# A change to a kernel

A Trainium2 kernel in Tile. Each change is traced through the code before it is run; then its result is given, and at the end why.

## The inputs

The reference program's inputs, by name, type and shape:

~~~text
x: float32 [16, 256, 32, 32]
L0_conv_w_proj: float32 [256, 768]
L0_conv_b_proj: float32 [768]
L0_conv_w_out: float32 [256, 256]
L0_conv_b_out: float32 [256]
L1_conv_gn1_w: float32 [256]
L1_conv_gn1_b: float32 [256]
L1_conv_gn2_w: float32 [256]
L1_conv_gn2_b: float32 [256]
L1_conv_qkv_w: float32 [768, 256]
L1_conv_proj_w: float32 [256, 256]
L1_conv_proj_b: float32 [256]
L1_conv_phys_bias: float32 [1, 8, 1, 1]
L1_conv_mlp_w1: float32 [1024, 256]
L1_conv_mlp_b1: float32 [1024]
L1_conv_mlp_w2: float32 [256, 1024]
L1_conv_mlp_b2: float32 [256]
~~~

## The kernel

This version passes the check below. Parts that the changes do not touch are left out, as marked.

~~~python
from contextlib import ExitStack
import concourse.bass as bass
import concourse.tile as tile
from concourse import mybir
from concourse.masks import make_identity
from concourse._compat import with_exitstack
F32 = mybir.dt.float32
I32 = mybir.dt.int32
AF = mybir.ActivationFunctionType
ALU = mybir.AluOpType
AX = mybir.AxisListType
P = 128
GROUPS = 32
EPS = 1e-5
HEADS0, D0 = 4, 64
HEADS1, D1 = 8, 32
TB = 512
HALF = P // 2
DEN_MAX = 1e25
DEN_MIN = 1e-20
class Later:
    def __init__(self):
        self.queue = []
    def after(self, steps, fn):
        self.queue.append([steps, fn])
    def tick(self):
        due = []
        for q in self.queue:
            q[0] -= 1
        due = [q for q in self.queue if q[0] <= 0]
        self.queue = [q for q in self.queue if q[0] > 0]
        for _, fn in due:
            fn()
    def flush(self):
        while self.queue:
            self.tick()
# ... lines 37 to 58 left out
):
    nc = tc.nc
    B, C, S = x.shape
    HID = mlp_w1T.shape[1]
    CC = C // P
    SB = S // P
    NT = S // TB
    HC = HID // P
    GSZ = C // GROUPS
    const = ctx.enter_context(tc.tile_pool(name="const", bufs=1))
    wp = const.tile([P, CC, 3, HEADS0, D0], F32, name="wp")
    for t in (1, 0, 2):
        for cc in range(CC):
            (nc.gpsimd if cc else nc.scalar).dma_start(
                wp[:, cc, t],
                w_proj[cc * P : (cc + 1) * P, :].rearrange(
                    "p (h t d) -> p t h d", t=3, d=D0
                )[:, t],
            )
    bp = b_proj.rearrange("(g i t d) -> i t d g", i=2, t=3, d=D0)
    bqk = const.tile([P, 3, HEADS0 // 2], F32, name="bqk")
    for i in range(2):
        for t in range(3):
            nc.gpsimd.dma_start(bqk[i * D0 : (i + 1) * D0, t, :], bp[i, t])
    pb = const.tile([P, HEADS1], F32, name="pb")
    nc.gpsimd.dma_start(pb, phys_bias.partition_broadcast(P))
    def load_vec(v, n, name):
        t = const.tile([P, n], F32, name=name)
        nc.gpsimd.dma_start(t, v.rearrange("(c p) -> p c", p=P))
        return t
    bo = load_vec(b_out, CC, "bo")
    g1w = load_vec(gn1_w, CC, "g1w")
    g1b = load_vec(gn1_b, CC, "g1b")
    g2w = load_vec(gn2_w, CC, "g2w")
    g2b = load_vec(gn2_b, CC, "g2b")
    pjb = load_vec(proj_b, CC, "pjb")
    m1b = load_vec(mlp_b1, HC, "m1b")
    m2b = load_vec(mlp_b2, CC, "m2b")
    def load_mat(w, name):
        k, n = w.shape
        t = const.tile([P, k // P, n], F32, name=name)
        nc.scalar.dma_start(t, w.rearrange("(c p) n -> p c n", p=P))
        return t
    wo = load_mat(w_out, "wo")
    wq = load_mat(qkv_wT, "wq")
    wpj = load_mat(proj_wT, "wpj")
    w1 = load_mat(mlp_w1T, "w1")
    w2 = load_mat(mlp_w2T, "w2")
    ident = const.tile([P, P], F32, name="ident")
    make_identity(nc, ident)
    gind = const.tile([P, P // GSZ], F32, name="gind")
    nc.vector.tensor_reduce(
        gind, ident.rearrange("p (g j) -> p g j", j=GSZ), AX.X, ALU.add
    )
    gavg = const.tile([P, P // GSZ, GSZ], F32, name="gavg")
    nc.vector.tensor_scalar(
        gavg,
        gind.unsqueeze(2).to_broadcast([P, P // GSZ, GSZ]),
        1.0 / GSZ,
        None,
        ALU.mult,
    )
    gavg = gavg.rearrange("p g j -> p (g j)")
    mhalf = const.tile([P, CC], F32, name="mhalf")
    nc.gpsimd.memset(mhalf, -0.5)
    ones = const.tile([P, D0], F32, name="ones")
    nc.gpsimd.memset(ones, 1.0)
    ebias = const.tile([P, HEADS1], F32, name="ebias")
    nc.scalar.activation(ebias, pb, AF.Exp)
    eones = const.tile([P, HEADS1, D1], F32, name="eones")
    nc.vector.tensor_copy(eones, ebias.unsqueeze(2).to_broadcast([P, HEADS1, D1]))
    bvo = const.tile([P, CC], F32, name="bvo")
    in_range = const.tile([P, 1], I32, name="in_range")
    with ExitStack() as first:
        first_pass(
            first, tc, x, out,
            dict(
                wp=wp, bqk=bqk, pb=pb, bo=bo, g1w=g1w, g1b=g1b, g2w=g2w,
                g2b=g2b, pjb=pjb, m1b=m1b, m2b=m2b, wo=wo, wq=wq, wpj=wpj, w1=w1,
                w2=w2, ident=ident, gavg=gavg, mhalf=mhalf, ones=ones, eones=eones,
                bvo=bvo,
                in_range=in_range,
            ),
        )
    good = nc.values_load(in_range[0:1, 0:1], min_val=0, max_val=1)
    with tc.If(good == 0):
        with ExitStack() as again:
            general_pass(
                again, tc, x, out,
                dict(
                    wp=wp, bqk=bqk, pb=pb, bo=bo, g1w=g1w, g1b=g1b, g2w=g2w,
                    g2b=g2b, pjb=pjb, m1b=m1b, m2b=m2b, wo=wo, wq=wq, wpj=wpj, w1=w1,
                    w2=w2, ident=ident, gavg=gavg, mhalf=mhalf, b_proj=b_proj,
                ),
            )
def first_pass(ctx, tc, x, out, k):
    nc = tc.nc
    B, C, S = x.shape
    CC, SB, NT = C // P, S // P, S // TB
    HC = k["w1"].shape[2] // P
    later = Later()
    act = ctx.enter_context(tc.tile_pool(name="act", bufs=1))
    work = ctx.enter_context(tc.tile_pool(name="work", bufs=2))
    small = ctx.enter_context(tc.tile_pool(name="small", bufs=2))
    ps_s = ctx.enter_context(
        tc.tile_pool(name="ps_s", bufs=1, space=bass.MemoryType.PSUM)
    )
    ps_a = ctx.enter_context(
        tc.tile_pool(name="ps_a", bufs=1, space=bass.MemoryType.PSUM)
    )
    dram = ctx.enter_context(
        tc.tile_pool(name="dram", bufs=4, space=bass.MemoryType.DRAM)
    )
    order, kept = [0, 1, 2], set()
    def use(n):
        order.remove(n)
        order.append(n)
    def wide(name, n=None):
        if n is None:
            n = next(m for m in order if m not in kept)
        use(n)
        return ps_s.tile([P, 2, TB], F32, tag=f"s{n}", name=name)
    def bank(name, n):
        return ps_a.tile([P, TB], F32, tag=f"b{n}", name=name)
    dsum, isum = (act.tile([P, 4 * TB // P], F32, name=n) for n in ("dsum", "isum"))
    for tot in (dsum, isum):
        nc.gpsimd.memset(tot, 0.0)
    def load_x(b):
        t = act.tile([P, CC, S], F32, tag="x", name=f"x_{b}", bufs=3)
        for cc in range(CC):
            nc.sync.dma_start(t[:, cc, :], x[b, cc * P : (cc + 1) * P, :])
        return t
    cols = [P]
    def product(o, w, r, **flags):
        for c0 in range(0, P, cols[0]):
            sl = slice(c0, c0 + cols[0])
            nc.tensor.matmul(o[sl], w[:, sl], r, **flags)
    def denominators(key, d, n, waits, then):
        w = 4 * TB // P
        spread = work.tile([P, w], F32, tag="spread", name=f"sp_{key}", bufs=2)
        row = dram.tile([4 * TB // n, n], F32, tag="row", name=f"row_{key}", bufs=4)
        full = work.tile([P, CC * TB], F32, tag="full", name=f"rd_{key}", bufs=1)[:, :n]
        nc.sync.dma_start(spread, d[::32].rearrange("p (a b) -> p a b", b=w))
        def invert():
            inverse = work.tile([P, w], F32, tag="inverse", name=f"inv_{key}", bufs=2)
            tc.keep_in_program_order(nc.vector.reciprocal(inverse, spread))
            nc.sync.dma_start(row.rearrange("r (a b) -> (r a) b", b=w), inverse)
            nc.gpsimd.tensor_add(dsum, dsum, spread)
            nc.gpsimd.tensor_add(isum, isum, inverse)
            num = P * n // (4 * TB)
            for r in range(P // num):
                nc.sync.dma_start(
                    full[r * num : (r + 1) * num], row[r].partition_broadcast(num)
                )
            later.after(waits[1], lambda: then(full))
        later.after(waits[0], invert)
    def den_copy(key, den):
        d = work.tile([P, TB], F32, tag="d", name=f"d_{key}", bufs=1)
        nc.scalar.copy(d, den)
        return d
    def attention_a(b, qT, kT, v, project):
        key, D, lag = f"a_{b}", D0, 2
        items = [(t, c) for t in range(NT) for c in range(CC)]
        units = [(i, kb) for i in range(len(items)) for kb in range(SB)]
        res = act.tile([P, CC, S], F32, tag="res", name=f"res_{key}")
        accs, held, sums = {}, {}, {}
        def scores(i, kb):
# ... lines 226 to 238 left out
            e = work.tile([P, 2, TB], F32, tag="e", name=f"e_{key}_{i}_{kb}", bufs=8)
            nc.scalar.activation(e, s, AF.Exp, scale=float(D) ** -0.5)
            return i, kb, e
        def weigh(i, kb, e):
            t, c = items[i]
            if kb == 0:
                if i % 2:
                    acc = wide(f"acc_{key}_{i}", 2)
                    accs[i] = [acc[:, h, :] for h in range(2)]
                else:
                    accs[i] = [bank(f"acc_{key}_{i}_{h}", h) for h in range(2)]
            for h in range(2):
                for g in range(2):
                    nc.tensor.matmul(
                        accs[i][h][g * D : (g + 1) * D, :],
                        v[h * HALF : (h + 1) * HALF, kb, c * 2 + g],
                        e[h * HALF : (h + 1) * HALF, g, :],
                        start=(kb == 0),
                        stop=(kb == SB - 1),
                    )
            if kb == 0:
                held[i] = e
                return
            if kb == 1:
                sums[i] = work.tile([P, 2, TB], F32, tag="es", name=f"es_{key}_{i}", bufs=4)
            nc.vector.tensor_add(sums[i], held[i] if kb == 1 else sums[i], e)
            if kb == SB - 1:
                r = res[:, c, t * TB : (t + 1) * TB]
                one, two = accs.pop(i)
                nc.scalar.copy(r, one)
                nc.vector.tensor_add(r, r, two)
                if i % 2:
                    kept.discard(2)
                if c == CC - 1:
                    later.after(1, lambda: normalise(t))
        def normalise(t):
            half = TB // 2
            den = wide(f"den_{key}_{t}")[:, 0, :]
            for c in range(CC):
                for g in range(2):
                    for h in range(2):
                        j = (2 * g + h) * 32
                        nc.tensor.matmul(
                            den[j : j + 32, c * half : (c + 1) * half],
                            k["ones"][:, :32],
                            sums[t * CC + c][:, g, h * half : (h + 1) * half],
                            start=True,
                            stop=True,
                        )
            denominators(
                f"{key}_{t}", den_copy(f"{key}_{t}", den), CC * TB,
                (2, 5) if t < NT - 1 else (1, 1),
                lambda full: scale(t, full),
            )
        def scale(t, full):
            r = res[:, :, t * TB : (t + 1) * TB]
            halves = [
                y.rearrange(form, c=CC, h=2)
                for y, form in ((r, "p c (h q) -> p c h q"), (full, "p (h c q) -> p c h q"))
            ]
            tc.keep_in_program_order(nc.vector.tensor_mul(halves[0], *halves))
            later.after(1 if t < NT - 1 else 4, lambda: project(t, res))
        cols[0] = 32
        pending = []
        for n, u in enumerate(units):
            pending.append(scores(*u))
            if n == len(units) - 1:
                break
            if n >= lag:
                weigh(*pending.pop(0))
            yield
        while pending:
            weigh(*pending.pop(0))
            if not pending:
                cols[0] = P
            yield
    def attention_b(b, qT, kT, v, project):
        key, D = f"b_{b}", D1
        G = P // D
        items = [(NT - 1, 0)]
        items += [(t, 0) for t in range(NT - 1)] + [(t, 1) for t in range(NT)]
        units = [(i, kb) for i in range(len(items)) for kb in range(0, SB, 2)]
        res, sums = {}, {}
        def scores(i, kb):
            t, c = items[i]
            es = []
            for m in range(2):
                if m == 0:
                    one, two = (bank(f"s_{key}_{i}_{kb}_{n}", n) for n in range(2))
                    tiles = [None, wide(f"s_{key}_{i}_{kb}_1")]
                    outs = [one, two, tiles[1][:, 0, :], tiles[1][:, 1, :]]
                else:
                    tiles = [wide(f"s_{key}_{i}_{kb + 1}_{n}") for n in range(2)]
                    outs = [tiles[g // 2][:, g % 2, :] for g in range(G)]
                for g in range(G):
                    for h in range(0, P, HALF):
# ... lines 335 to 342 left out
                for n in range(G // 2):
                    e = work.tile(
# ... lines 345 to 353 left out
        def add(i, kb, es, block):
            if kb == 0 and block == 0:
                sums[i] = [
                    work.tile([P, 2, TB], F32, tag="es", name=f"es_{key}_{i}_{n}", bufs=4)
                    for n in range(G // 2)
                ]
                return
            for n in range(G // 2):
                d = sums[i][n]
                ins = nc.vector.tensor_add(d, es[n] if kb == 0 else d, es[2 * block + n])
                if block:
                    tc.keep_in_program_order(ins)
        def weigh(i, kb, es):
            t, c = items[i]
            acc = bank(f"acc_{key}_{i}_{kb}", 0)
            for m in range(2):
                for g in range(G):
                    nc.tensor.matmul(
                        acc[g * D : (g + 1) * D, :],
                        v[:, kb + m, c * G + g],
                        es[2 * m + g // 2][:, g % 2, :],
                        start=(m == 0),
                        stop=(m == 1),
                    )
            if t not in res:
                res[t] = act.tile(
                    [P, CC, TB], F32, tag="res1" if t == NT - 1 else "res",
                    name=f"res_{key}_{t}",
                )
            r = res[t][:, c, :]
            if kb == 0:
                nc.scalar.copy(r, acc)
            else:
                nc.vector.tensor_add(r, r, acc)
            if kb == SB - 2:
                later.after(1, lambda: normalise(i, r, i == len(items) - 1))
        def normalise(i, r, last):
            t, c = items[i]
            den = bank(f"den_{key}_{i}", 1)
            for g in range(G):
                nc.tensor.matmul(
                    den[g * D : (g + 1) * D, :],
                    k["eones"][:, c * G + g],
                    sums[i][g // 2][:, g % 2, :],
                    start=True,
                    stop=True,
                )
            denominators(
                f"{key}_{i}", den_copy(f"{key}_{i}", den), TB,
                ((3, 5) if b + 1 < B else (1, 1)) if last else (1, 1),
                lambda full: scale(i, r, last, full),
            )
        def scale(i, r, last, full):
            t, c = items[i]
            tc.keep_in_program_order(nc.vector.tensor_mul(r, r, full))
            if c == CC - 1:
                wait = (10 if b + 1 < B else 1) if last else 1
                later.after(wait, lambda: project(t, res[t]))
        cols[0] = D
        pending = None
        for u in units:
            now = scores(*u)
            add(*now, 0)
            if pending:
                weigh(*pending)
            add(*now, 1)
            pending = now
            yield
        weigh(*pending)
        yield
        cols[0] = P
    def out_proj(key, w, nk, src, bias, xs, t, stats):
        ps = wide(f"{key}_{t}")
        for co in range(CC):
            for kc in range(nk):
                product(
                    ps[:, co, :],
                    w[:, kc, co * P : (co + 1) * P],
                    src(kc),
                    start=(kc == 0),
                    stop=(kc == nk - 1),
                )
        for co in range(CC):
            y = xs[:, co, t * TB : (t + 1) * TB]
            nc.vector.scalar_tensor_tensor(
                y, ps[:, co, :], bias[:, co : co + 1], y, ALU.add, ALU.add
            )
            if stats is not None:
                nc.vector.bn_stats(stats[:, co, t, :], y)
    def group_norm(key, src, stats, gw, gb, tag, out_tile, wait):
        st = {}
        def averages(name, src):
            ps = wide(name)
            if cols[0] == P:
                product(ps[:, 0, :CC], k["gavg"], src, start=True, stop=True)
                return [(slice(0, P), ps[:, 0, :CC])]
            halves = [slice(h, h + HALF) for h in range(0, P, HALF)]
            for n, sl in enumerate(halves):
                nc.tensor.matmul(
                    ps[sl, n, :CC], k["gavg"][sl, sl], src[sl], start=True, stop=True
                )
            return [(sl, ps[sl, n, :CC]) for n, sl in enumerate(halves)]
        def means():
            mv = small.tile([P, CC, 2], F32, tag="mv", name=f"mv_{key}")
            for cc in range(CC):
                nc.vector.bn_aggr(mv[:, cc, :], stats[:, cc].rearrange("p t k -> p (t k)"))
            mean_c = small.tile([P, CC], F32, tag="mean_c", name=f"mean_c_{key}")
            nc.vector.tensor_copy(mean_c, mv[:, :, 0])
            st.update(mv=mv, mean_c=mean_c)
            later.after(wait, variances)
        def variances():
            mean = small.tile([P, CC], F32, tag="mean", name=f"mean_{key}")
            for sl, ps in averages(f"gm_{key}", st["mean_c"]):
                nc.vector.tensor_copy(mean[sl], ps)
            dv = small.tile([P, CC], F32, tag="dv", name=f"dv_{key}")
            nc.vector.tensor_sub(dv, st["mean_c"], mean)
            nc.vector.tensor_mul(dv, dv, dv)
            tv = small.tile([P, CC], F32, tag="tv", name=f"tv_{key}")
            nc.vector.tensor_add(tv, dv, st["mv"][:, :, 1])
            st.update(mean=mean, tv=tv)
            later.after(1 if cols[0] == P else 2, apply)
        def apply():
            rstd = small.tile([P, CC], F32, tag="rstd", name=f"rstd_{key}")
            for sl, ps in averages(f"gv_{key}", st["tv"]):
                nc.vector.tensor_scalar(rstd[sl], ps, EPS, None, ALU.add)
            nc.gpsimd.tensor_tensor(rstd, rstd, k["mhalf"], ALU.pow)
            a = small.tile([P, CC], F32, tag="ga", name=f"ga_{key}")
            nc.vector.tensor_mul(a, rstd, gw)
            ma = small.tile([P, CC], F32, tag="gma", name=f"gma_{key}")
            nc.vector.tensor_mul(ma, st["mean"], a)
            c = small.tile([P, CC], F32, tag="gc", name=f"gc_{key}")
            nc.vector.tensor_sub(c, gb, ma)
            y = act.tile([P, CC, S], F32, tag=tag, name=f"gn_{key}")
            out_tile.append(y)
            for t in range(NT):
                sl = slice(t * TB, (t + 1) * TB)
                for cc in range(CC):
                    nc.vector.tensor_scalar(
                        y[:, cc, sl], src[:, cc, sl],
                        a[:, cc : cc + 1], c[:, cc : cc + 1], ALU.mult, ALU.add,
                    )
        means()
    def qkv(key, D, src, weights, b_qk, v_scale, qT, kT, v_dst):
        def qk(ch, which, t):
            ps = wide(f"qk_{key}_{ch}_{which}_{t}")[:, 0]
            for cc in range(CC):
                product(
                    ps,
                    weights(cc, which)[:, ch * P : (ch + 1) * P],
                    src[:, cc, t * TB : (t + 1) * TB],
                    start=(cc == 0),
                    stop=(cc == CC - 1),
                )
            d = (kT if which else qT)[:, ch, t * TB : (t + 1) * TB]
            if b_qk is None:
                nc.scalar.copy(d, ps)
            else:
                nc.scalar.activation(
                    d, ps, AF.Identity, bias=b_qk[:, which, ch : ch + 1]
                )
        def v(n):
            ps = wide(f"v_{key}_{n}")[:, 0]
            for i in range(2):
                sb = 2 * n + i
                for cc in range(CC):
                    product(
                        ps[:, i * C : (i + 1) * C],
                        src[:, cc, sb * P : (sb + 1) * P],
                        weights(cc, 2),
                        start=(cc == 0),
                        stop=(cc == CC - 1),
                    )
            d = v_dst[:, 2 * n : 2 * n + 2]
            ps = ps.rearrange("p (b h d) -> p b h d", b=2, d=D)
            if v_scale is None:
                nc.scalar.copy(d, ps)
            else:
                nc.vector.tensor_mul(
                    d, ps, v_scale.unsqueeze(1).to_broadcast([P, 2, C // D, D])
                )
        return (
            [
                lambda ch=ch, which=which, t=t: qk(ch, which, t)
                for ch in range(CC) for which in (1, 0) for t in range(NT)
            ],
            [lambda n=n: v(n) for n in range(SB // 2)],
        )
    def qkv_0(b, xb):
        q = act.tile([P, CC, S], F32, tag="q0", name=f"q0_{b}")
        kk = act.tile([P, CC, S], F32, tag="k0", name=f"k0_{b}")
        v = act.tile([P, SB, HEADS0, D0], F32, tag="v0", name=f"v0_{b}")
        return (q, kk, v), qkv(
            f"a{b}", D0, xb,
            lambda cc, which: k["wp"][:, cc, which].rearrange("p h d -> p (h d)"),
            k["bqk"], None, q, kk, v,
        )
    def qkv_1(b, xn):
        q = act.tile([P, CC, S], F32, tag="q1", name=f"q1_{b}")
        kk = act.tile([P, CC, S], F32, tag="k1", name=f"k1_{b}")
        v = act.tile([P, SB, HEADS1, D1], F32, tag="v1", name=f"v1_{b}")
        return (q, kk, v), qkv(
            f"b{b}", D1, xn,
            lambda cc, which: k["wq"][:, cc, which * C : (which + 1) * C],
            None, k["eones"], q, kk, v,
        )
    def attention_0(b, qkv_tiles, xb, norm):
        q, kk, v = qkv_tiles
        stats = small.tile([P, CC, NT, 6], F32, tag="st0", name=f"st0_{b}", bufs=2)
        def project(t, res):
            out_proj(
                f"o{b}", k["wo"], CC,
                lambda kc: res[:, kc, t * TB : (t + 1) * TB],
                k["bvo"], xb, t, stats,
            )
            if t == NT - 1:
                norm(stats)
        return attention_a(b, q, kk, v, project)
    def attention_1(b, qkv_tiles, xb, norm):
        q, kk, v = qkv_tiles
        stats = small.tile([P, CC, NT, 6], F32, tag="st1", name=f"st1_{b}", bufs=2)
        def project(t, res):
            out_proj(
                f"j{b}", k["wpj"], CC,
                lambda kc: res[:, kc, :],
                k["pjb"], xb, t, stats,
            )
            if t == NT - 1:
                norm(stats)
        return attention_b(b, q, kk, v, project)
    def mlp(b, xb, hn):
        gs = {}
        def hidden(t, hc):
            ps = wide(f"m1_{b}_{t}_{hc}")[:, 0, :]
            for cc in range(CC):
                nc.tensor.matmul(
                    ps,
                    k["w1"][:, cc, hc * P : (hc + 1) * P],
                    hn[0][:, cc, t * TB : (t + 1) * TB],
                    start=(cc == 0),
                    stop=(cc == CC - 1),
                )
            g = work.tile([P, TB], F32, tag="g", name=f"g_{b}_{t}_{hc}", bufs=16)
            nc.scalar.activation(g, ps, AF.Gelu, bias=k["m1b"][:, hc : hc + 1])
            gs[t, hc] = g
        def reduce(t, co, half):
            n = TB // 2
            ps = wide(f"m2_{b}_{t}_{co}_{half}")[:, 0, :n]
            for hc in range(HC):
                product(
                    ps,
                    k["w2"][:, hc, co * P : (co + 1) * P],
                    gs[t, hc][:, half * n : (half + 1) * n],
                    start=(hc == 0),
                    stop=(hc == HC - 1),
                )
            y = xb[:, co, t * TB + half * n : t * TB + (half + 1) * n]
            nc.vector.scalar_tensor_tensor(
                y, ps, k["m2b"][:, co : co + 1], y, ALU.add, ALU.add
            )
            if half:
                nc.sync.dma_start(
                    out[b, co * P : (co + 1) * P, t * TB : (t + 1) * TB],
                    xb[:, co, t * TB : (t + 1) * TB],
                )
        return (
            [lambda t=t, hc=hc: hidden(t, hc) for t in range(NT) for hc in range(HC)],
            [
                lambda t=t, co=co, half=half: reduce(t, co, half)
                for t in range(NT) for co in range(CC) for half in range(2)
            ],
        )
    def run(stage, fill=None):
        for n, _ in enumerate(stage):
            pieces = fill.get(n, ()) if fill else ()
            if n > last:
                run_pieces(pieces, False)
            later.tick()
            if n <= last:
                run_pieces(pieces, False)
    def run_pieces(pieces, tick=True):
        for piece in pieces:
            piece()
            if tick:
                later.tick()
    xs = {0: load_x(0)}
    tiles0, (first_qk, first_v) = qkv_0(0, xs[0])
    run_pieces(first_qk + first_v)
    def fold_bias():
        ps = wide("bvo")[:, 0, :]
        for co in range(CC):
            for kc in range(CC):
                nc.tensor.matmul(
                    ps[:, co : co + 1],
                    k["wo"][:, kc, co * P : (co + 1) * P],
                    k["bqk"][:, 2, kc : kc + 1],
                    start=(kc == 0),
                    stop=(kc == CC - 1),
                )
        nc.vector.tensor_add(k["bvo"], ps[:, :CC], k["bo"])
    later.after(2, fold_bias)
    hidden, outputs = [], []
    last = NT * CC * SB // 2 - 1
    for b in range(B):
        if b + 1 < B:
            xs[b + 1] = load_x(b + 1)
        xn = []
        run(
            attention_0(
                b, tiles0, xs[b],
                lambda st, b=b, xn=xn: group_norm(
                    f"g{b}", xs[b], st, k["g1w"], k["g1b"], "res", xn, 3
                ),
            )
        )
        first = []
        if b + 1 < B:
            tiles0, (first_qk, first_v) = qkv_0(b + 1, xs[b + 1])
            first = first_qk + first_v
        run_pieces(first if b == 0 else hidden)
        later.flush()
        tiles1, (qk, v) = qkv_1(b, xn[0])
        n = len(qk) // CC
        run_pieces(qk[:n] + v[:1])
        own = [v[1], qk[n], v[2], qk[n + 1], v[3], *qk[n + 2 :]]
        fill = {m: own[2 * m : 2 * m + 2] for m in range((len(own) + 1) // 2)}
        now, end = outputs, []
        if b == 0:
            first = []
        if b == B - 1:
            now, end = outputs[:4], outputs[4:]
        rest = [[piece] for piece in now]
        at = len(fill)
        if first:
            fill[at - 1] = fill[at - 1] + first[:1]
            fill[last + 1] = first[-1:]
            pairs = [first[1:4], first[4:7], first[7:9], first[9:-1]]
            for m, pair in enumerate(pairs):
                rest.insert(3 * m + 2, pair)
        for m, pieces in enumerate(rest):
            fill[at + m] = pieces
        hn = []
        run(
            attention_1(
                b, tiles1, xs[b],
                lambda st, b=b, hn=hn: group_norm(
                    f"h{b}", xs[b], st, k["g2w"], k["g2b"], "q1", hn,
                    4 if b + 1 < B else 2,
                ),
            ),
            fill,
        )
        run_pieces(end)
        hidden, outputs = mlp(b, xs[b], hn)
    later.flush()
    run_pieces(hidden + outputs)
    ok = small.tile([P, 2], F32, name="ok", bufs=1)
    for j, (what, most) in enumerate(((dsum, DEN_MAX), (isum, 1.0 / DEN_MIN))):
        top = small.tile([P, 1], F32, tag="top", name=f"top_{j}")
        nc.vector.tensor_reduce(top, what, AX.X, ALU.add)
        nc.vector.tensor_scalar(ok[:, j : j + 1], top, most, None, ALU.is_le)
    both = small.tile([P, 1], F32, name="both", bufs=1)
    nc.vector.tensor_mul(both, ok[:, 0:1], ok[:, 1:2])
    row = bank("ok_row", 0)
    nc.tensor.transpose(row[0:1, :P], both, k["ident"])
    least = small.tile([P, 1], F32, name="least", bufs=1)
    nc.vector.tensor_reduce(least[0:1], row[0:1, :P], AX.X, ALU.min)
    nc.vector.tensor_copy(k["in_range"][0:1], least[0:1])
def general_pass(ctx, tc, x, out, k):
    nc = tc.nc
    B, C, S = x.shape
    CC, SB, NT, QT = C // P, S // P, S // TB, TB // P
    HC = k["w1"].shape[2] // P
    act = ctx.enter_context(tc.tile_pool(name="g_act", bufs=1))
    work = ctx.enter_context(tc.tile_pool(name="g_work", bufs=2))
    small = ctx.enter_context(tc.tile_pool(name="g_small", bufs=2))
    ps_s = ctx.enter_context(
        tc.tile_pool(name="g_ps_s", bufs=2, space=bass.MemoryType.PSUM)
    )
    ps_m = ctx.enter_context(
        tc.tile_pool(name="g_ps_m", bufs=4, space=bass.MemoryType.PSUM)
    )
    bv = small.tile([P, HEADS0, D0], F32, name="bv", bufs=1)
# ... lines 736 to 739 left out
    pbs = small.tile([P, HEADS1], F32, name="pbs", bufs=1)
    nc.vector.tensor_scalar(pbs, k["pb"], float(D1) ** 0.5, None, ALU.mult)
    def mm_tile(name):
        return ps_m.tile([P, TB], F32, tag="mm", name=name)
    def attention(key, H, D, qA, kA, vA, scale, bias, resT):
        nb = H // qA.shape[1]
        per = P // D
        for t in range(NT):
            tb = slice(t * TB, (t + 1) * TB)
            for h in range(H):
                lo, sl = (h % nb) * 64, h // nb
                nm = small.tile([P, QT], F32, tag="nm", name=f"nm_{key}_{t}_{h}")
                for j in range(QT):
                    qb = t * QT + j
                    s = ps_s.tile([P, NT, TB], F32, tag="s", name=f"m_{key}_{t}_{h}_{j}")
# ... lines 755 to 778 left out
                for kb in range(SB):
                    s = ps_s.tile([P, NT, TB], F32, tag="s", name=f"w_{key}_{t}_{h}_{kb}")
# ... lines 781 to 787 left out
                    e = work.tile([P, TB], F32, tag="e", name=f"e_{key}_{t}_{h}_{kb}")
# ... lines 789 to 799 left out
                rden = work.tile([P, TB], F32, tag="rden", name=f"rden_{key}_{t}_{h}")
# ... lines 801 to 804 left out
                )
    def out_proj(key, w, nk, src, bias, xs, t, stats):
        for co in range(CC):
            ps = mm_tile(f"{key}_{t}_{co}")
            for kc in range(nk):
                nc.tensor.matmul(
                    ps,
                    w[:, kc, co * P : (co + 1) * P],
                    src(kc),
                    start=(kc == 0),
                    stop=(kc == nk - 1),
                )
            y = xs[:, co, t * TB : (t + 1) * TB]
            nc.vector.scalar_tensor_tensor(
                y, ps, bias[:, co : co + 1], y, ALU.add, ALU.add
            )
            if stats is not None:
                nc.vector.bn_stats(stats[:, co, t, :], y)
    def group_norm(key, src, stats, gw, gb):
        def tiny(name):
            return small.tile([P, CC], F32, tag=name, name=f"{name}_{key}")
        mv = small.tile([P, CC, 2], F32, tag="mv", name=f"mv_{key}")
        for cc in range(CC):
            nc.vector.bn_aggr(mv[:, cc, :], stats[:, cc].rearrange("p t k -> p (t k)"))
        mean_c, mean, dv, sq, tv = (tiny(n) for n in ("mean_c", "mean", "dv", "sq", "tv"))
        ve, rstd, a, ma, c = (tiny(n) for n in ("ve", "rstd", "a", "ma", "c"))
        nc.vector.tensor_copy(mean_c, mv[:, :, 0])
        ps = mm_tile(f"gm_{key}")
        nc.tensor.matmul(ps[:, :CC], k["gavg"], mean_c, start=True, stop=True)
        nc.vector.tensor_copy(mean, ps[:, :CC])
        nc.vector.tensor_sub(dv, mean_c, mean)
        nc.vector.tensor_mul(sq, dv, dv)
        nc.vector.tensor_add(tv, sq, mv[:, :, 1])
        ps2 = mm_tile(f"gv_{key}")
        nc.tensor.matmul(ps2[:, :CC], k["gavg"], tv, start=True, stop=True)
        nc.vector.tensor_scalar(ve, ps2[:, :CC], EPS, None, ALU.add)
        nc.gpsimd.tensor_tensor(rstd, ve, k["mhalf"], ALU.pow)
        nc.vector.tensor_mul(a, rstd, gw)
        nc.vector.tensor_mul(ma, mean, a)
        nc.vector.tensor_sub(c, gb, ma)
        y = act.tile([P, CC, S], F32, tag="gn", name=f"gn_{key}")
        for cc in range(CC):
            nc.vector.tensor_scalar(
                y[:, cc, :], src[:, cc, :],
                a[:, cc : cc + 1], c[:, cc : cc + 1], ALU.mult, ALU.add,
            )
        return y
    def qkv(key, H, D, src, weights, b_qk, b_v):
        nb, per = (1, 2) if D == 64 else (2, 4)
        qA = act.tile([P, H // nb, S], F32, tag="qA", name=f"qA_{key}")
        kA = act.tile([P, H // nb, S], F32, tag="kA", name=f"kA_{key}")
        vA = act.tile([P, SB, H, 2, D], F32, tag="vA", name=f"vA_{key}")
        for i in range(nb):
            nc.gpsimd.memset(kA[i * 64 + D : i * 64 + D + 1], 1.0)
        nc.gpsimd.memset(vA[:, :, :, 1, :], 1.0)
        for ch in range(CC):
            for which, dst in ((0, qA), (1, kA)):
                for t in range(NT):
                    ps = mm_tile(f"qk_{key}_{ch}_{which}_{t}")
                    for cc in range(CC):
                        nc.tensor.matmul(
                            ps,
                            weights(cc, which)[:, ch * P : (ch + 1) * P],
                            src[:, cc, t * TB : (t + 1) * TB],
                            start=(cc == 0),
                            stop=(cc == CC - 1),
                        )
                    for i in range(per):
                        h = ch * per + i
                        lo = (h % nb) * 64
                        d = dst[lo : lo + D, h // nb, t * TB : (t + 1) * TB]
                        p = ps[i * D : (i + 1) * D, :]
                        if b_qk is None:
                            nc.vector.tensor_copy(d, p)
                        else:
                            bias = b_qk[i * D : (i + 1) * D, which, ch : ch + 1]
                            nc.vector.tensor_scalar(d, p, bias, None, ALU.add)
        for sb in range(SB):
            ps = mm_tile(f"v_{key}_{sb}")
            for cc in range(CC):
                nc.tensor.matmul(
                    ps[:, :C],
                    src[:, cc, sb * P : (sb + 1) * P],
                    weights(cc, 2),
                    start=(cc == 0),
                    stop=(cc == CC - 1),
                )
            psv = ps[:, :C].rearrange("p (h d) -> p h d", d=D)
            if b_v is None:
                nc.vector.tensor_copy(vA[:, sb, :, 0, :], psv)
            else:
                nc.vector.tensor_tensor(vA[:, sb, :, 0, :], psv, b_v, ALU.add)
        return qA, kA, vA
    with tc.For_i(0, B, 1) as b:
        xb = act.tile([P, CC, S], F32, tag="x", name="gx")
# ... lines 900 to 902 left out
        res = act.tile([P, CC, S], F32, tag="res", name="gres")
        st = small.tile([P, CC, NT, 6], F32, tag="st", name="gst0")
# ... lines 905 to 919 left out
        res1 = act.tile([P, CC, S], F32, tag="res", name="gres1")
        st1 = small.tile([P, CC, NT, 6], F32, tag="st", name="gst1")
# ... lines 922 to 936 left out
        for t in range(NT):
            g = act.tile([P, HC, TB], F32, tag="g", name=f"gg_{t}")
# ... lines 939 to 955 left out
def kernel(**inputs):
# ... lines 957 to 962 left out
    B, C, H, W = x.shape
# ... lines 964 to 978 left out
    for name, a in given.items():
        a = _np.ascontiguousarray(a)
        arrays[f"in_{name}_dram"] = a
        args.append(nc.dram_tensor(f"in_{name}_dram", a.shape, _mybir.dt.from_np(a.dtype), kind="ExternalInput").ap())
    args.append(nc.dram_tensor("out_0_dram", (B, C, H * W), F32, kind="ExternalOutput").ap())
# ... lines 984 to 988 left out
~~~

## The check

Each version is built for the chip and then run in the instruction-level simulator with its race detector on. The run must end, and the outputs must be finite and agree with the reference within bounds. A version can fail by a data race, a semaphore race, a deadlock, NaN or inf, wrong values, a read of memory that it has not written, or a refusal by the build. The simulator fills memory that was never written with NaN and refuses most reads of bytes that still belong to an earlier tile. Tile gives a tile its slot at its first write; tiles of one tag take their slots in the order in which the code first writes them, while other ready work may be reordered; a deadlock over slots is found when the kernel is built.

## Change 1, to the kernel above

~~~diff
--- before.py
+++ after.py
@@ -75,13 +75,14 @@
                     "p (h t d) -> p t h d", t=3, d=D0
                 )[:, t],
             )
-    bp = b_proj.rearrange("(g i t d) -> i t d g", i=2, t=3, d=D0)
     bqk = const.tile([P, 3, HEADS0 // 2], F32, name="bqk")
-    for i in range(2):
-        for t in range(3):
-            nc.gpsimd.dma_start(bqk[i * D0 : (i + 1) * D0, t, :], bp[i, t])
     pb = const.tile([P, HEADS1], F32, name="pb")
-    nc.gpsimd.dma_start(pb, phys_bias.partition_broadcast(P))
+    ident = const.tile([P, P], F32, name="ident")
+    make_identity(nc, ident)
+    mhalf = const.tile([P, CC], F32, name="mhalf")
+    nc.gpsimd.memset(mhalf, -0.5)
+    ones = const.tile([P, D0], F32, name="ones")
+    nc.gpsimd.memset(ones, 1.0)
     def load_vec(v, n, name):
         t = const.tile([P, n], F32, name=name)
         nc.gpsimd.dma_start(t, v.rearrange("(c p) -> p c", p=P))
@@ -97,15 +98,24 @@
     def load_mat(w, name):
         k, n = w.shape
         t = const.tile([P, k // P, n], F32, name=name)
-        nc.scalar.dma_start(t, w.rearrange("(c p) n -> p c n", p=P))
+        weights.append((t, w.rearrange("(c p) n -> p c n", p=P)))
         return t
+    weights = []
     wo = load_mat(w_out, "wo")
     wq = load_mat(qkv_wT, "wq")
     wpj = load_mat(proj_wT, "wpj")
     w1 = load_mat(mlp_w1T, "w1")
     w2 = load_mat(mlp_w2T, "w2")
-    ident = const.tile([P, P], F32, name="ident")
-    make_identity(nc, ident)
+    def load_rest():
+        bp = b_proj.rearrange("(g i t d) -> i t d g", i=2, t=3, d=D0)
+        for t in (1, 0):
+            for i in range(2):
+                nc.sync.dma_start(bqk[i * D0 : (i + 1) * D0, t, :], bp[i, t])
+        nc.sync.dma_start(pb, phys_bias.partition_broadcast(P))
+        for i in range(2):
+            nc.sync.dma_start(bqk[i * D0 : (i + 1) * D0, 2, :], bp[i, 2])
+        for t, w in weights:
+            nc.sync.dma_start(t, w)
     gind = const.tile([P, P // GSZ], F32, name="gind")
     nc.vector.tensor_reduce(
         gind, ident.rearrange("p (g j) -> p g j", j=GSZ), AX.X, ALU.add
@@ -119,14 +129,11 @@
         ALU.mult,
     )
     gavg = gavg.rearrange("p g j -> p (g j)")
-    mhalf = const.tile([P, CC], F32, name="mhalf")
-    nc.gpsimd.memset(mhalf, -0.5)
-    ones = const.tile([P, D0], F32, name="ones")
-    nc.gpsimd.memset(ones, 1.0)
     ebias = const.tile([P, HEADS1], F32, name="ebias")
-    nc.scalar.activation(ebias, pb, AF.Exp)
     eones = const.tile([P, HEADS1, D1], F32, name="eones")
-    nc.vector.tensor_copy(eones, ebias.unsqueeze(2).to_broadcast([P, HEADS1, D1]))
+    def exp_bias():
+        nc.scalar.activation(ebias, pb, AF.Exp)
+        nc.vector.tensor_copy(eones, ebias.unsqueeze(2).to_broadcast([P, HEADS1, D1]))
     bvo = const.tile([P, CC], F32, name="bvo")
     in_range = const.tile([P, 1], I32, name="in_range")
     with ExitStack() as first:
@@ -136,7 +143,7 @@
                 wp=wp, bqk=bqk, pb=pb, bo=bo, g1w=g1w, g1b=g1b, g2w=g2w,
                 g2b=g2b, pjb=pjb, m1b=m1b, m2b=m2b, wo=wo, wq=wq, wpj=wpj, w1=w1,
                 w2=w2, ident=ident, gavg=gavg, mhalf=mhalf, ones=ones, eones=eones,
-                bvo=bvo,
+                bvo=bvo, load_rest=load_rest, exp_bias=exp_bias,
                 in_range=in_range,
             ),
         )
@@ -170,6 +177,7 @@
         tc.tile_pool(name="dram", bufs=4, space=bass.MemoryType.DRAM)
     )
     order, kept = [0, 1, 2], set()
+    handed = []
     def use(n):
         order.remove(n)
         order.append(n)
@@ -180,14 +188,27 @@
         return ps_s.tile([P, 2, TB], F32, tag=f"s{n}", name=name)
     def bank(name, n):
         return ps_a.tile([P, TB], F32, tag=f"b{n}", name=name)
+    aside = []
+    def single(name):
+        return bank(name, aside.pop()) if aside else wide(name)[:, 0, :]
     dsum, isum = (act.tile([P, 4 * TB // P], F32, name=n) for n in ("dsum", "isum"))
     for tot in (dsum, isum):
         nc.gpsimd.memset(tot, 0.0)
     def load_x(b):
         t = act.tile([P, CC, S], F32, tag="x", name=f"x_{b}", bufs=3)
-        for cc in range(CC):
-            nc.sync.dma_start(t[:, cc, :], x[b, cc * P : (cc + 1) * P, :])
+        n = S if b else TB
+        for s0 in range(0, S, n):
+            for cc in range(CC):
+                nc.sync.dma_start(
+                    t[:, cc, s0 : s0 + n], x[b, cc * P : (cc + 1) * P, s0 : s0 + n]
+                )
         return t
+    def keep_warm(what, n):
+        ps = bank("warm", 1)
+        for _ in range(n):
+            nc.tensor.matmul(
+                ps[:, : what.shape[1]], what[:, :P], what, start=True, stop=True
+            )
     cols = [P]
     def product(o, w, r, **flags):
         for c0 in range(0, P, cols[0]):
@@ -268,12 +289,13 @@
                 nc.scalar.copy(r, one)
                 nc.vector.tensor_add(r, r, two)
                 if i % 2:
-                    kept.discard(2)
+                    later.after(2, lambda: kept.discard(2))
                 if c == CC - 1:
-                    later.after(1, lambda: normalise(t))
+                    later.after(2 if t < NT - 1 else 1, lambda: normalise(t))
         def normalise(t):
             half = TB // 2
-            den = wide(f"den_{key}_{t}")[:, 0, :]
+            both = wide(f"den_{key}_{t}")
+            den = both[:, 0, :]
             for c in range(CC):
                 for g in range(2):
                     for h in range(2):
@@ -290,6 +312,8 @@
                 (2, 5) if t < NT - 1 else (1, 1),
                 lambda full: scale(t, full),
             )
+            if t == 0 and handed:
+                handed.pop()(lambda co: both[:, co, :], (1, 0))
         def scale(t, full):
             r = res[:, :, t * TB : (t + 1) * TB]
             halves = [
@@ -297,7 +321,8 @@
                 for y, form in ((r, "p c (h q) -> p c h q"), (full, "p (h c q) -> p c h q"))
             ]
             tc.keep_in_program_order(nc.vector.tensor_mul(halves[0], *halves))
-            later.after(1 if t < NT - 1 else 4, lambda: project(t, res))
+            if t == NT - 1:
+                later.after(4, lambda: project(t, res)())
         cols[0] = 32
         pending = []
         for n, u in enumerate(units):
@@ -311,6 +336,11 @@
             weigh(*pending.pop(0))
             if not pending:
                 cols[0] = P
+                co_parts = project(0, res)
+                co_parts(cos=(0,))
+                yield
+                co_parts(cos=(1,))
+                break
             yield
     def attention_b(b, qT, kT, v, project):
         key, D = f"b_{b}", D1
@@ -389,6 +419,7 @@
                 later.after(1, lambda: normalise(i, r, i == len(items) - 1))
         def normalise(i, r, last):
             t, c = items[i]
+            at_end = last and b == B - 1
             den = bank(f"den_{key}_{i}", 1)
             for g in range(G):
                 nc.tensor.matmul(
@@ -398,17 +429,29 @@
                     start=True,
                     stop=True,
                 )
+            if at_end:
+                full = work.tile([P, CC * TB], F32, tag="full", name="rd_end", bufs=1)
+                nc.vector.reciprocal(full[:, :TB], den)
+                scale(i, r, last, full[:, :TB])
+                for tot, what in ((dsum, den), (isum, full[:, :TB])):
+                    part = small.tile([P, 1], F32, tag="part", name="part")
+                    nc.vector.tensor_reduce(part, what, AX.X, ALU.add)
+                    nc.gpsimd.tensor_add(tot[:, :1], tot[:, :1], part)
+                return
             denominators(
                 f"{key}_{i}", den_copy(f"{key}_{i}", den), TB,
-                ((3, 5) if b + 1 < B else (1, 1)) if last else (1, 1),
+                (3, 5) if last else (1, 1),
                 lambda full: scale(i, r, last, full),
             )
         def scale(i, r, last, full):
             t, c = items[i]
             tc.keep_in_program_order(nc.vector.tensor_mul(r, r, full))
             if c == CC - 1:
-                wait = (10 if b + 1 < B else 1) if last else 1
-                later.after(wait, lambda: project(t, res[t]))
+                issue = project(t, res[t])
+                if last and b + 1 < B:
+                    handed.append(issue)
+                else:
+                    later.after(1, issue)
         cols[0] = D
         pending = None
         for u in units:
@@ -422,25 +465,42 @@
         weigh(*pending)
         yield
         cols[0] = P
-    def out_proj(key, w, nk, src, bias, xs, t, stats):
-        ps = wide(f"{key}_{t}")
-        for co in range(CC):
-            for kc in range(nk):
-                product(
-                    ps[:, co, :],
-                    w[:, kc, co * P : (co + 1) * P],
-                    src(kc),
-                    start=(kc == 0),
-                    stop=(kc == nk - 1),
-                )
-        for co in range(CC):
-            y = xs[:, co, t * TB : (t + 1) * TB]
-            nc.vector.scalar_tensor_tensor(
-                y, ps[:, co, :], bias[:, co : co + 1], y, ALU.add, ALU.add
-            )
-            if stats is not None:
+    def out_proj(key, w, src, bias, xs, t, stats, then):
+        todo = list(range(CC))
+        def issue(outs=None, cos=range(CC)):
+            apart = outs is None and cols[0] == P
+            if apart:
+                outs = lambda co: bank(f"{key}_{t}_{co}", co)
+            elif outs is None:
+                both = wide(f"{key}_{t}")
+                outs = lambda co: both[:, co, :]
+            ps = {}
+            def leave(co):
+                y = xs[:, co, t * TB : (t + 1) * TB]
+                nc.vector.scalar_tensor_tensor(
+                    y, ps[co], bias[:, co : co + 1], y, ALU.add, ALU.add
+                )
                 nc.vector.bn_stats(stats[:, co, t, :], y)
-    def group_norm(key, src, stats, gw, gb, tag, out_tile, wait):
+                todo.remove(co)
+            for co in cos:
+                ps[co] = outs(co)
+                for kc in range(CC):
+                    product(
+                        ps[co],
+                        w[:, kc, co * P : (co + 1) * P],
+                        src(kc),
+                        start=(kc == 0),
+                        stop=(kc == CC - 1),
+                    )
+                if apart:
+                    leave(co)
+            if not apart:
+                for co in cos:
+                    leave(co)
+            if not todo and then:
+                then()
+        return issue
+    def group_norm(key, src, stats, gw, gb, tag, out_tile, wait, at_end=False):
         st = {}
         def averages(name, src):
             ps = wide(name)
@@ -465,6 +525,8 @@
             mean = small.tile([P, CC], F32, tag="mean", name=f"mean_{key}")
             for sl, ps in averages(f"gm_{key}", st["mean_c"]):
                 nc.vector.tensor_copy(mean[sl], ps)
+            if at_end:
+                keep_warm(k["ident"], 4)
             dv = small.tile([P, CC], F32, tag="dv", name=f"dv_{key}")
             nc.vector.tensor_sub(dv, st["mean_c"], mean)
             nc.vector.tensor_mul(dv, dv, dv)
@@ -476,6 +538,8 @@
             rstd = small.tile([P, CC], F32, tag="rstd", name=f"rstd_{key}")
             for sl, ps in averages(f"gv_{key}", st["tv"]):
                 nc.vector.tensor_scalar(rstd[sl], ps, EPS, None, ALU.add)
+            if at_end:
+                keep_warm(k["ident"], 10)
             nc.gpsimd.tensor_tensor(rstd, rstd, k["mhalf"], ALU.pow)
             a = small.tile([P, CC], F32, tag="ga", name=f"ga_{key}")
             nc.vector.tensor_mul(a, rstd, gw)
@@ -495,7 +559,7 @@
         means()
     def qkv(key, D, src, weights, b_qk, v_scale, qT, kT, v_dst):
         def qk(ch, which, t):
-            ps = wide(f"qk_{key}_{ch}_{which}_{t}")[:, 0]
+            ps = single(f"qk_{key}_{ch}_{which}_{t}")
             for cc in range(CC):
                 product(
                     ps,
@@ -512,7 +576,7 @@
                     d, ps, AF.Identity, bias=b_qk[:, which, ch : ch + 1]
                 )
         def v(n):
-            ps = wide(f"v_{key}_{n}")[:, 0]
+            ps = single(f"v_{key}_{n}")
             for i in range(2):
                 sb = 2 * n + i
                 for cc in range(CC):
@@ -560,25 +624,21 @@
         q, kk, v = qkv_tiles
         stats = small.tile([P, CC, NT, 6], F32, tag="st0", name=f"st0_{b}", bufs=2)
         def project(t, res):
-            out_proj(
-                f"o{b}", k["wo"], CC,
+            return out_proj(
+                f"o{b}", k["wo"],
                 lambda kc: res[:, kc, t * TB : (t + 1) * TB],
-                k["bvo"], xb, t, stats,
-            )
-            if t == NT - 1:
-                norm(stats)
+                k["bvo"], xb, t, stats, (lambda: norm(stats)) if t == NT - 1 else None,
+            )
         return attention_a(b, q, kk, v, project)
     def attention_1(b, qkv_tiles, xb, norm):
         q, kk, v = qkv_tiles
         stats = small.tile([P, CC, NT, 6], F32, tag="st1", name=f"st1_{b}", bufs=2)
         def project(t, res):
-            out_proj(
-                f"j{b}", k["wpj"], CC,
+            return out_proj(
+                f"j{b}", k["wpj"],
                 lambda kc: res[:, kc, :],
-                k["pjb"], xb, t, stats,
-            )
-            if t == NT - 1:
-                norm(stats)
+                k["pjb"], xb, t, stats, (lambda: norm(stats)) if t == NT - 1 else None,
+            )
         return attention_b(b, q, kk, v, project)
     def mlp(b, xb, hn):
         gs = {}
@@ -635,9 +695,14 @@
             piece()
             if tick:
                 later.tick()
+    nothing = work.tile([P, TB], F32, tag="d", name="nothing", bufs=1)
+    nc.vector.memset(nothing, 0.0)
+    keep_warm(nothing, 3)
     xs = {0: load_x(0)}
+    k["load_rest"]()
     tiles0, (first_qk, first_v) = qkv_0(0, xs[0])
     run_pieces(first_qk + first_v)
+    k["exp_bias"]()
     def fold_bias():
         ps = wide("bvo")[:, 0, :]
         for co in range(CC):
@@ -674,13 +739,20 @@
         tiles1, (qk, v) = qkv_1(b, xn[0])
         n = len(qk) // CC
         run_pieces(qk[:n] + v[:1])
-        own = [v[1], qk[n], v[2], qk[n + 1], v[3], *qk[n + 2 :]]
+        def early(piece):
+            aside.append(0)
+            piece()
+        own = [lambda: early(v[1]), qk[n], v[2], qk[n + 1], v[3], *qk[n + 2 :]]
         fill = {m: own[2 * m : 2 * m + 2] for m in range((len(own) + 1) // 2)}
         now, end = outputs, []
         if b == 0:
             first = []
         if b == B - 1:
-            now, end = outputs[:4], outputs[4:]
+            now, end = outputs[:5], outputs[5:]
+        if not first:
+            fill = {m: [piece] for m, piece in enumerate(own[::2] + own[1::2])}
+            fill.update({len(own) + 2 * m: [piece] for m, piece in enumerate(now)})
+            now = []
         rest = [[piece] for piece in now]
         at = len(fill)
         if first:
@@ -697,7 +769,7 @@
                 b, tiles1, xs[b],
                 lambda st, b=b, hn=hn: group_norm(
                     f"h{b}", xs[b], st, k["g2w"], k["g2b"], "q1", hn,
-                    4 if b + 1 < B else 2,
+                    4 if b + 1 < B else 2, b == B - 1,
                 ),
             ),
             fill,
~~~

### Trace

1. Hunks in order.
   - Setup: `ident`, `mhalf` and `ones` move up. The `bqk`, `pb` and weight loads move into `load_rest` on the sync queue. The `ebias`/`eones` work moves into `exp_bias`.
   - Helpers: `handed`, `aside`, `single`, `keep_warm` (bank tag b1), and `load_x` split by TB for b = 0.
   - attention_a: `kept.discard(2)` two ticks later, `normalise(0)` two ticks later. A handed projection reuses the `den` tile, and `project(0)` moves to the end, on banks b0 and b1.
   - attention_b: an `at_end` path with reciprocal straight from PSUM, the new tag `part`, and the last projection handed to the next batch.
   - `out_proj` becomes a closure with `todo`. `group_norm` gains `at_end` warm matmuls.
   - `qkv` uses `single`. The driver adds `nothing` (tag d), `early`, and a new `fill` order.

2. Sizes. HEADS0*D0 = 256 gives CC = 2. The code treats only t = 0 and t = NT-1. The slices `first[1:4] ... first[9:-1]` fit 12 pieces, that is 8 qk plus 4 v, so NT = 2 and SB = 8. PSUM is three `[P, 2, TB]` tags (6 banks) plus b0 and b1: 8 banks, the count the Trainium skill gives, with no new tag.

3. Who writes the moved constants before their first reads? `k["load_rest"]()` comes before `qkv_0(0, ...)`, whose `b_qk[:, which, ch : ch + 1]` is the first read of `bqk`. `wo` and `bqk[:, 2]` are read in `fold_bias`, later still. `exp_bias` runs after the first qkv pieces. `eones` is first read in `qkv_1` and in attention_b's `normalise`, both later in the code, and `pb` is loaded by then. `weights = []` precedes every `load_mat` call. `ident` precedes `gind`. All closed. The moved loads are plain same-dtype copies without accumulate, which the Trainium skill allows on the sync queue.

4. `nothing` is memset by Vector before `keep_warm(nothing, 3)`. The output `ps[:, :512]` fills one bank, and the stationary operand is `[P, 128]`. The warm tile is written with `start=True` and has no reader; its slot is free after its last matmul. With `ident` the width is 128. Nothing unwritten is read.

5. attention_a has 32 units and lag 2. Unit 15 (item 1, kb 7) is weighed at n = 17. The discard and `normalise(0)` are both queued for 2 ticks and both fire at the tick of n = 18, discard first. Item 3 begins with unit 24, scored at n = 24. Where `kept` gains 2 is in the left-out part of `scores`; nothing is assumed beyond that a later discard only keeps slot s2 protected longer. Could the discard of item 1 remove item 3's protection? It fires at n = 18, before any unit of item 3 exists.

6. The handed projection. In attention_b of batch b, n runs 0 to 16, and the last weigh at n = 16 queues `normalise`, which fires at that same tick. Waits (3, 5) put `invert` at n = 2 and `scale` at n = 7 of the next attention_a, where `handed.append(issue)` runs. `handed.pop()` is at n = 18, after that. It writes `both[:, 1, :]`, then `both[:, 0, :]`, where `den` was. Is `den` still needed? `den_copy` issued its `nc.scalar.copy(d, den)` just before on the same tile, so the write-after-read is tracked, and `denominators` works from `d`. Both halves are left by `leave(1)` and `leave(0)`, `todo` empties, and `then()` calls the norm.

7. Does `hn[0]` exist when `hidden` runs? `means` at n = 18, `variances` four ticks on at n = 22, `apply` two more at n = 24 because `cols[0]` is 32. `run_pieces(hidden)` follows the whole stage. The q1 slot was last read by the finished attention_b, and hidden reads `hn` before `qkv_1` first writes the next q1. The res1 tile is read at n = 18, before the next attention_b. `full` for `rd_b_3` ends at n = 7; the next writer of that tag is the invert at n = 20.

8. End of attention_a. Pending units 29, 30 and 31 are weighed at indices 31, 32 and 33. At 33 `cols[0] = P`, then `co_parts(cos=(0,))` uses bank b0. Scale of t = 0 ran at 18 + 2 + 5 = 25, so `res` is normalised. `yield` lets the tick of 33 call `normalise(1)`; `kept` may still hold 2, and `wide` has other slots. Then `cos=(1,)` uses b1. Items 0 and 2 used b0 and b1 and were copied long before; item 3 uses s2.

9. Is the t = 0 statistic ready for the norm? `todo` becomes [1], then []. `then` is None for t = 0. For t = 1: invert, scale and four more ticks give the sixth piece of `run_pieces`, then `norm(stats)`. Both halves of `stats` are written first in the code. The new `gn` tile with tag "res" is written after the last matmul that reads `res`, so no slot cycle appears. `bvo` comes from `fold_bias` well before.

10. Tag es, four slots: delaying `normalise(0)` to n = 18 keeps `sums[0]` and `sums[1]` live. `sums[2]` is first written at unit 17, weighed at n = 19, and attention_b's last two were read at its n = 16. At most four are live.

11. New `fill` without `first`. `own` has 7 pieces: v1, qk4, v2, qk5, v3, qk6, qk7. The order becomes v1, v2, v3, qk7, qk4, qk5, qk6 at n = 0..6. Weigh of unit m happens in stage m + 1: v pieces 1, 2 and 3 run after stages 0, 1 and 2 and are used in stages 2, 3 and 4. Chunk 1 (qk4..qk7) is first used by item 2, unit 8, after n = 6. In the last batch, outputs go to 7, 9, 11, 13 and 15; the stage has indices to 16, so all five run, and `outputs[5:]` run after.

12. `early(v[1])` puts the v product on b0 after stage 0's scores, which were already read by exp, and before stage 1's. Its Vector read is queued before the next b0 tile, and `aside` is popped at once. The lambda reads `v` within its own iteration.

13. `at_end`: `den` on b1 is filled by four 32-row groups, each `k["eones"]` slice giving 32 columns, so all 128 partitions are written. Reciprocal has one PSUM input, `full` is SBUF. `part` is SBUF, so the gpsimd adds touch no PSUM. The running sums into `dsum[:, :1]` likely stay far below 1e25. `project` follows one tick later with `cols[0] = P`, on b0 and b1, after the reads of `den` in code order. Warm matmuls on b1 come after `leave(1)`.

14. Tail timing for the last batch: three end pieces tick the projection and means (1) and variances (3); `later.flush()` then runs `apply` before `hidden + outputs`. `hn[0]` is set.

15. Weighing. No printed line gives a premature read, a slot cycle or an illegal operand. The riskiest new access is the handed projection overwriting `den` in `both`; the scalar copy in `den_copy`, issued earlier on the same tile, closes it. The residue is the left-out `scores` code and its use of `kept`. The forecast is a pass.

Verdict before the run: it passes the check (chance of passing: 83 in 100).

### Result

The version deadlocked.

~~~text
DeadlockException: Deadlock detected!
Tile x_3_3690 (needed by I-3691, InstDMACopy from kernel.py::202) is waiting for a slot of tag 'x' of pool 'act' (bufs=3); all of that tag's slots are held by x_0_132, x_1_210, x_2_1695.
Tile res_b_0_0_1137 (needed by I-1138, InstTensorCopy from kernel.py::415) is waiting for a slot of tag 'res' of pool 'act' (bufs=1); all of that tag's slots are held by gn_g0_757.
Tile s_b_0_1_4_0_1160 (needed by I-1163, InstMatmult from kernel.py::366) is waiting for a slot of tag 'b0' of pool 'ps_a' (bufs=1); all of that tag's slots are held by acc_b_0_1_0_1128.
Tile qk_b0_1_0_0_1205 (needed by I-1206, InstMatmult from kernel.py::216) is waiting for a slot of tag 's0' of pool 'ps_s' (bufs=1); all of that tag's slots are held by s_b_0_1_4_1_1162.
Tile s_b_0_1_6_1_1217 (needed by I-1222, InstMatmult from kernel.py::366) is waiting for a slot of tag 's2' of pool 'ps_s' (bufs=1); all of that tag's slots are held by s_b_0_1_5_0_1176.
Tile s_b_0_1_7_0_1231 (needed by I-1233, InstMatmult from kernel.py::366) is waiting for a slot of tag 's1' of pool 'ps_s' (bufs=1); all of that tag's slots are held by s_b_0_1_5_1_1177.
If the tiles on a line above must be live at the same time, raise bufs= for their tag or give some of them another tag.
  line 1056, in kernel: with _tile.TileContext(nc) as tc:
~~~

## Trying a fix

The `res` line names `gn_g0`, held in the only `res` slot against `res_b_0_0`. The new `fill` for batches without `first` puts seven readers of `gn_g0` after stages 0 to 6. Item 1 is (0, 0); its unit 4 is weighed in stage 5, where `nc.scalar.copy(r, acc)` first writes `res_b_0_0`. `qk_b0_1_0_0` still reads `gn_g0` after stage 6. It waits for s0, held by `s_b_0_1_4_1`; that stage's `s_b_0_1_4_0` waits for b0, held by `acc_b_0_1_0`, whose copy waits for `res`. The `x`, s1 and s2 lines lie further on. All seven pieces must precede stage 5. The last batch shares the line; batches with `first` finish by stage 3. Spreading over stages 0 to 4 fits, without a second 16 KiB-per-partition-class tile.

~~~diff
--- before.py
+++ after.py
@@ -751,5 +751,7 @@
             now, end = outputs[:5], outputs[5:]
         if not first:
-            fill = {m: [piece] for m, piece in enumerate(own[::2] + own[1::2])}
+            fill = {}
+            for m, piece in enumerate(own[::2] + own[1::2]):
+                fill.setdefault(5 * m // len(own), []).append(piece)
             fill.update({len(own) + 2 * m: [piece] for m, piece in enumerate(now)})
             now = []
~~~

The pieces now fall after stages 0, 0, 1, 2, 2, 3 and 4, so every read of `gn_g0` precedes the stage 5 write. The three v pieces come after stages 0, 0 and 1, ahead of their weighs in stages 2, 3 and 4, and chunk 1 is ready before unit 8. No tile is added; two stages draw one more PSUM slot in turn, as the paired `fill` does. The outputs stay at 7 to 15. A fault behind this one, in the handed projection or at the end, is the remaining risk. Chance of passing: 88 in 100.

The patched version passed the check.

The pass confirms that ending the seven reads by stage 4 cures the deadlock; the patch, not run on a chip, mends the real order. It gives up one piece a stage after stages 0 and 2, and the spread to stage 6. The try's "16 KiB-per-partition-class" is false: `[P, CC, S]` in F32 is 8 KiB per partition. Its "All seven pieces must precede stage 5" is stricter than the messages show: the only one of the seven pieces that they list as waiting is `qk_b0_1_0_0`, issued after stage 6, and qk5 after stage 5 is not among them. Why `s_b_0_1_4_1` keeps s0 while `s_b_0_1_4_0` waits rests partly on left-out lines of `scores`. The other hunks were not tested alone.

## Why change 1 failed

The rule comes from the check's slot description: with `bufs=1`, the first write of a tag's next tile waits until every use of the earlier tile is done. A use issued behind that write, and held up by what the write holds up, closes a ring. Before the change, two pieces a stage put the last read of `xn[0]` after stage 3, two stages ahead of the write.

On a chip. The build stops while the instructions are being ordered, so no program exists and nothing reaches a chip.

The trace in hindsight. Step 11 went wrong. It listed the order correctly, "v1, v2, v3, qk7, qk4, qk5, qk6 at n = 0..6", but tested only when the products are needed: "Chunk 1 (qk4..qk7) is first used by item 2, unit 8, after n = 6". It did not ask how long the source tile may stay live.

Step 9 treated tag "res" in one direction only: the `gn` tile following attention_a's `res`. The next tenant, `tag="res1" if t == NT - 1 else "res"` in `weigh`, was not traced. Setting its first write, in stage 5, beside qk5 after stage 5 and qk6 after stage 6 shows the crossing. Step 15's "No printed line gives a premature read, a slot cycle or an illegal operand" falls with it.

Step 11 also left unsaid that b = 0 takes the new order, through `first = []`. The stage and tick counts in steps 5 to 8 hold on recount.

To carry over. When a change delays pieces that read a tile, find the later tile of the same tag that takes its slot, and the stage of its first write. A delayed read issued behind that write must not wait for anything that the write holds up, even if its own result is needed much later. Issuing every such read before the write is the plain way to ensure this.
